# A change to a kernel

A Trainium2 kernel in raw Bass. Each change is traced through the code before it is run; then its result is given, and at the end why.

## The reference

~~~python
import numpy as np
import jax
import jax.numpy as jnp
def _softmax(x, axis=-1):
    return jax.nn.softmax(x, axis=axis)
def _gelu(x):
    return jax.nn.gelu(x, approximate=True)
def _silu(x):
    return jax.nn.silu(x)
def _sigmoid(x):
    return jax.nn.sigmoid(x)
def _layernorm(x, axis=-1, eps=1e-05):
    m = jnp.mean(x, axis=axis, keepdims=True)
    v = jnp.var(x, axis=axis, keepdims=True)
    return (x - m) / jnp.sqrt(v + eps)
def _scatter_add(tgt, idx, src, axis=0):
    return tgt.at[idx].add(src)
def _segment_sum(src, seg, n):
    return jax.ops.segment_sum(src, seg, n)
kernel_name = 'mk_sandwich_d1_jaxref_r8_bdc7f3'
def setup_inputs(seed: int=0):
    np.random.seed(seed)
    _w = jnp.asarray
    def _L0_attn_setup():
        import jax, jax.numpy as jnp
        import numpy as np
        B, T, C = (64, 32, 128)
        N_HEAD, HEAD_SIZE, KV_RANK = (16, 64, 128)
        BLOCK_SIZE = 32
        key = jax.random.key(seed)
        ks = jax.random.split(key, 5)
        HD = N_HEAD * HEAD_SIZE
        def init(k, shape):
            fan_in = shape[0]
            bound = 1.0 / np.sqrt(fan_in)
            return jax.random.uniform(k, shape, jnp.float32, -bound, bound)
        return {'x': jax.random.normal(ks[0], (B, T, C), jnp.float32), 'w_kv_down': init(ks[1], (C, KV_RANK)), 'w_kv_up': init(ks[2], (KV_RANK, 2 * HD)), 'w_q': init(ks[3], (C, HD)), 'w_out': init(ks[4], (HD, C))}
    _L0_attn_in = _L0_attn_setup()
    def _L0_ffn_setup():
        import jax, jax.numpy as jnp
        import numpy as np
        B, S, D, F, E = (1, 128, 128, 512, 8)
        EPS = 1e-05
        def _sublayer(xs, g, b, W1e, b1e, W2e, b2e):
            mu = jnp.mean(xs, axis=-1, keepdims=True)
            var = jnp.mean(jnp.square(xs - mu), axis=-1, keepdims=True)
            h = (xs - mu) * jax.lax.rsqrt(var + EPS) * g + b
            return xs + jax.nn.relu(h @ W1e.T + b1e) @ W2e.T + b2e
        key = jax.random.key(seed)
        ks = jax.random.split(key, 4)
        x = jax.random.normal(ks[0], (B, S, D), jnp.float32)
        centroids = jax.random.normal(ks[1], (E, D), jnp.float32) * 0.1
        gamma = jnp.ones((E, D), jnp.float32)
        beta = jnp.zeros((E, D), jnp.float32)
        W1 = jax.random.normal(ks[2], (E, F, D), jnp.float32) * 0.02
        b1 = jnp.zeros((E, F), jnp.float32)
        W2 = jax.random.normal(ks[3], (E, D, F), jnp.float32) * 0.02
        b2 = jnp.zeros((E, D), jnp.float32)
        return {'x': x, 'centroids': centroids, 'gamma': gamma, 'beta': beta, 'W1': W1, 'b1': b1, 'W2': W2, 'b2': b2}
    _L0_ffn_in = _L0_ffn_setup()
    _d = {'L0_attn_x': _L0_attn_in['x'], 'L0_attn_w_kv_down': _L0_attn_in['w_kv_down'], 'L0_attn_w_kv_up': _L0_attn_in['w_kv_up'], 'L0_attn_w_q': _L0_attn_in['w_q'], 'L0_attn_w_out': _L0_attn_in['w_out'], 'L0_ffn_centroids': _L0_ffn_in['centroids'], 'L0_ffn_gamma': _L0_ffn_in['gamma'], 'L0_ffn_beta': _L0_ffn_in['beta'], 'L0_ffn_W1': _L0_ffn_in['W1'], 'L0_ffn_b1': _L0_ffn_in['b1'], 'L0_ffn_W2': _L0_ffn_in['W2'], 'L0_ffn_b2': _L0_ffn_in['b2']}
    _x0 = _d['L0_attn_x']
    _d['L0_attn_x'] = jax.random.normal(jax.random.fold_in(jax.random.key(seed), 1), (32, 256, 128), dtype=_x0.dtype)
    del _x0
    return _d
def reference(L0_attn_x, L0_attn_w_kv_down, L0_attn_w_kv_up, L0_attn_w_q, L0_attn_w_out, L0_ffn_centroids, L0_ffn_gamma, L0_ffn_beta, L0_ffn_W1, L0_ffn_b1, L0_ffn_W2, L0_ffn_b2):
    def _L0_attn_ref(x, w_kv_down, w_kv_up, w_q, w_out):
        import jax, jax.numpy as jnp
        import numpy as np
        B, T, C = (64, 32, 128)
        N_HEAD, HEAD_SIZE, KV_RANK = (16, 64, 128)
        BLOCK_SIZE = 32
        Bx, Tx, Cx = x.shape
        HD = N_HEAD * HEAD_SIZE
        latent_kv = x @ w_kv_down
        kv = latent_kv @ w_kv_up
        k, v = (kv[..., :HD], kv[..., HD:])
        k = k.reshape(Bx, Tx, N_HEAD, HEAD_SIZE)
        v = v.reshape(Bx, Tx, N_HEAD, HEAD_SIZE)
        q = (x @ w_q).reshape(Bx, Tx, N_HEAD, HEAD_SIZE)
        scale = HEAD_SIZE ** (-0.5)
        att = jnp.einsum('bqhd,bkhd->bhqk', q, k) * scale
        causal = jnp.tril(jnp.ones((Tx, Tx), dtype=bool))
        att = jnp.where(causal, att, -jnp.inf)
        att = jax.nn.softmax(att, axis=-1)
        y = jnp.einsum('bhqk,bkhd->bqhd', att, v)
        y = y.reshape(Bx, Tx, HD)
        return y @ w_out
    def _L0_ffn_ref(x, centroids, gamma, beta, W1, b1, W2, b2):
        import jax, jax.numpy as jnp
        import numpy as np
        B, S, D, F, E = (1, 128, 128, 512, 8)
        EPS = 1e-05
        def _sublayer(xs, g, b, W1e, b1e, W2e, b2e):
            mu = jnp.mean(xs, axis=-1, keepdims=True)
            var = jnp.mean(jnp.square(xs - mu), axis=-1, keepdims=True)
            h = (xs - mu) * jax.lax.rsqrt(var + EPS) * g + b
            return xs + jax.nn.relu(h @ W1e.T + b1e) @ W2e.T + b2e
        feats = x.reshape(-1, x.shape[-1])
        scores = jax.lax.stop_gradient(feats @ centroids.T)
        expert = jnp.argmax(scores, axis=1)
        onehot = jax.nn.one_hot(expert, E, dtype=feats.dtype)
        alpha = jax.nn.sigmoid(jnp.sum(feats * centroids[expert], axis=-1, keepdims=True))
        ys = jax.vmap(_sublayer, in_axes=(None, 0, 0, 0, 0, 0, 0))(feats, gamma, beta, W1, b1, W2, b2)
        y = jnp.einsum('te,etd->td', onehot, ys)
        out = alpha * y + (1.0 - alpha) * feats
        return out.reshape(x.shape)
    x = L0_attn_x
    x = x + _layernorm(_L0_attn_ref(_layernorm(x, axis=-1), L0_attn_w_kv_down, L0_attn_w_kv_up, L0_attn_w_q, L0_attn_w_out), axis=-1)
    x = x + _layernorm(_L0_ffn_ref(_layernorm(x, axis=-1), L0_ffn_centroids, L0_ffn_gamma, L0_ffn_beta, L0_ffn_W1, L0_ffn_b1, L0_ffn_W2, L0_ffn_b2), axis=-1)
    return x
_drawn_inputs = setup_inputs
def setup_inputs(seed=0):
    import zlib
    import numpy as np
    out = dict(_drawn_inputs(seed))
    spreads = {'L0_ffn_gamma': (1.0, 0.6),
     'L0_ffn_beta': (0.0, 2.0),
     'L0_ffn_b1': (0.0, 0.755),
     'L0_ffn_b2': (0.0, 0.1)}
    factors = {}
    for name, (base, spread) in spreads.items():
        noise = np.random.default_rng([zlib.crc32(name.encode()), seed]).standard_normal(out[name].shape)
        drawn = base * np.exp(spread * noise) if base else spread * noise
        out[name] = jnp.asarray(drawn.astype(out[name].dtype))
    for name, factor in factors.items():
        out[name] = (out[name] * factor).astype(out[name].dtype)
    return out
~~~

## The kernel

This version passes the check below. Parts that the changes do not touch are left out, as marked.

~~~python
from contextlib import ExitStack
import concourse.bass as bass
from concourse import mybir
ALU = mybir.AluOpType
ACT = mybir.ActivationFunctionType
AX = mybir.AxisListType
F32 = mybir.dt.float32
F32R = mybir.dt.float32r
BF16 = mybir.dt.bfloat16
U32 = mybir.dt.uint32
I32 = mybir.dt.int32
P = 128
EPS = 1e-5
MASKED = -3.0e38
C_X = 128
C_GAIN = 256
C_EPS = 257
C_ID = 258
ROW = 260
NOWHERE = 1 << 20
QCOLS = ((0, P), (P, 3 * P))
def block_kernel(nc, x, wd_t, wup, wq_t, wo, cent_t, gamma_t, beta_t, ffn_w, out):
    ntok, C = x.shape
    T = 256
    NB = ntok // T
    HD = wup.shape[1] // 2
    D = 64
    NH = HD // D
    E = cent_t.shape[1]
    FB = ffn_w.shape[2] // (2 * P)
    PAIRS = NH // 2
    SLOTS = 2 * PAIRS
    ITERS = NB // 2
    PAD = 2 * T
    REGION = ntok + T
    TILES = ntok // T + E - 1
    assert C == P and PAIRS == 8 and NB % 2 == 0 and ITERS >= 2
    rows = nc.dram_tensor("routed_rows", [E * REGION + T, ROW], F32, kind="Internal").ap()
    with ExitStack() as ctx:
        def sb(name, shape, dt=F32):
            return ctx.enter_context(nc.sbuf_tensor(name, shape, dt))
        def ps(name, shape, dt=F32):
            return ctx.enter_context(nc.psum_tensor(name, shape, dt))
        def sem(name):
            return ctx.enter_context(nc.semaphore(name))
        psT = ps("psT", [P, 2, T])
        psS = ps("psS", [P, 2, 512])
        psP = ps("psP", [P, 2, 512])
        psZU = ps("psZU", [P, 2, 512])
        psZ = psZU[:, 0, :].rearrange("p (h q) -> p h q", h=2)
        psU = psZU[:, 1, :]
        psM = ps("psM", [P, 512])
        psB = (psP[:, :, 0:P], psZU[:, :, 0:P])
        psPh = psP[:, :, 0:384].rearrange("p e (n c) -> p e n c", c=64)
        psPx = psP[:, :, 384:512].rearrange("p e (t c) -> p t e c", t=2)
        def by_turn(buf):
            return buf.rearrange("p (t e c) -> p t e c", t=2, e=2)
        def by_half(buf, b):
            return buf[:, b].rearrange("p h (k e c) -> p e (h k) c", k=3, e=2)
# ... lines 60 to 70 left out
        before = sb("before", [P, P], BF16)
# ... lines 72 to 101 left out
        mv2 = sb("mv2", [P, 2, 2])
        ve2 = sb("ve2", [P, 2])
        rs2 = sb("rs2", [P, 2])
        an = sb("an", [P, 2, P])
        pay = sb("pay", [P, 2, 2, ROW])
        st3 = sb("st3", [P, 2, 6])
        mv3 = sb("mv3", [P, 2, 2])
        ve3 = sb("ve3", [P, 2])
        rs3 = sb("rs3", [P, 2])
        w3 = sb("w3", [P, 3, 2])
        rstd2 = sb("rstd2", [P, 2])
        sq2 = sb("sq2", [P, 2])
        best = sb("best", [P, 2])
        ea = sb("ea", [P, 2])
        ea1 = sb("ea1", [P, 2])
        alpha = sb("alpha", [P, 2])
        fn = sb("fn", [P, 2, P])
        ft = sb("ft", [P, T])
        hitr = sb("hitr", [P, 2, E])
        oh = sb("oh", [P, 2, E], BF16)
        base = sb("base", [P, 2, E])
        dsel = sb("dsel", [P, 2, E])
        dst = sb("dst", [P, 2, 2], U32)
        idf = sb("idf", [P, 2, 2])
        two_t = sb("two_t", [P, 2])
        wd_s = sb("wd_s", [P, P])
        wup_s = sb("wup_s", [P, 2 * HD])
        wq_s = sb("wq_s", [P, HD // P, P])
        wo_s = sb("wo_s", [P, HD // P, P])
        v_t = sb("v_t", [P, HD // P, P])
        names = """w_loaded q_loaded o_loaded ffnw_loaded ones_ready ident_ready consts_ready k_done k_hi_done q_done q_hi_done qk_split v_done v_copied b_done b_hi_done b_split
            bias_done bias_added weights_ready
            x_loaded xr_loaded st1_done mv1_done ve1_done rs1_done xn_ready xk_hi_done xn_tr xt_hi_done x_split xk_split
            t_ready t_hi_done t_split s_ready nmax_ready probs_ready rinv_ready norm_ready pt_ready p_hi_done p_split
            z_ready z_hi_done z_split u_done u_copied a_tr st2_done mv2_done ve2_done rs2_done a_norm x1_ready
            st3_done mv3_done r3_steps f_ready f_tr ft_ready scored argmax_steps onehot_ready ranked dest_steps
            dest_ready rows_written row_done nn_stored exp_done alpha_steps gain_steps gain_ready"""
        S = {n: sem(n) for n in names.split()}
        FU = 8
        regb = sb("regb", [P, E])
        padr = sb("padr", [P, PAD // P, ROW])
        cnt = sb("cnt", [P, E])
        cnti = sb("cnti", [P, 2, E], I32)
        ends = sb("ends", [P, E], I32)
        ntile = sb("ntile", [P, E])
        csum = sb("csum", [P, 3, E])
        tix = sb("tix", [P, TILES])
        tixi = sb("tixi", [P, TILES], I32)
        past = sb("past", [P, TILES, E])
        pastn = sb("pastn", [P, TILES, E])
        texp = sb("texp", [P, TILES])
        tpre = sb("tpre", [P, TILES])
        trow = sb("trow", [P, 3, TILES])
        table = sb("table", [P, TILES, 2], I32)
        fin = softmax[:].rearrange("p a k -> p (a k)")[:, 0:FU * 2 * ROW].rearrange("p (f t c) -> p f t c", f=FU, t=2)
        gg, on = xin, xres
        res = wq_s[:].rearrange("p (n t) c -> p n t c", t=2)
        ids = sb("ids", [P, 4, 2], U32)
        nt_hi, nt_lo = xt_hi, xt_lo
        w1 = sb("w1", [P, E, 2, FB * P], F32R)
        w1st = p_both[:].rearrange("p m b h k -> p (m b h k)")[:, 0:4 * FB * P].rearrange(
            "p (b m f) -> p b m f", b=2, m=2)
        B2 = W2 + FB * P
        b1st = sb("b1st", [P, 4, FB])
        b2row = sb("b2row", [P, E, P], F32R)
        picks = sb("picks", [P, P], F32R)
        assert 2 * HD == 2 * FB * T and HD // P == 2 * FB
        hid = wup_s[:].rearrange("p (b j t) -> p b j t", b=2, j=FB)
        gst = sb("gst", [P, 2, 6])
        carry = sb("carry", [P, 1])
        gmv = sb("gmv", [P, 2, 2, 2])
        gsd = sb("gsd", [P, 2, 2])
        grs = sb("grs", [P, 2, 2])
        for n in """pads_ready pad_stored ends_ready table_steps table_ready w1_hi_done w1_split w1st_ready b1st_ready
            b2_turned b2_hi_done b2_split
            nt_hi_done nt_ready relu_a relu_d n_tr h_done y_done g_steps gmv_ready gsd_ready
            grs_ready on_ready res_ready ids_ready""".split():
            S[n] = sem(n)
        f_loaded = [sem(f"f_loaded{i}") for i in range(FU)]
        stored = [sem(f"stored{i}") for i in range(FU)]
        psH = psS[:].rearrange("p b (j t) -> p (b j) t", j=2)
        psN, psY = psU, (psT, psZ)
        def hinted_loop(eng, first, end):
            return nc.Fori(first, end, engines=bass.OrderedEngineSet([eng.engine]), hint_back_edge=True)
        def ffn_phases(eng, slot):
            rest = TILES % FU
            for s in range(FU):
                slot(0, 0, s, lambda lag: s >= lag)
            with hinted_loop(eng, 1, TILES // FU) as it:
                m0 = eng.snap(it * FU)
                n0 = eng.snap(it * 16)
                for s in range(FU):
                    slot(m0, n0, s, lambda lag: True)
            n = TILES // FU
            for s in range(FU):
                slot(n * FU, n * 16, s, lambda lag: s - lag < rest)
            for s in range(rest + 5 - FU):
                slot((n + 1) * FU, (n + 1) * 16, s, lambda lag: s + FU - lag < rest)
        def pad(eng, experts):
            eng.wait_ge(S["ends_ready"], 1)
            for e in experts:
                row = eng.value_load(ends[0:1, e:e + 1], min_val=0, max_val=(e + 1) * REGION - PAD)
                eng.dma_start(rows[bass.ds(row, PAD), :].rearrange("(t p) c -> p t c", p=P),
                              padr[:]).then_inc(S["pad_stored"], 16)
        def ffn_sp(sp):
            sp.wait_ge(S["table_ready"], 1)
            def slot(m0, n0, s, live):
                if not live(0):
                    return
                if live(FU):
                    sp.wait_ge(S["res_ready"], m0 + s - 7)
                    sp.wait_ge(S["ids_ready"], m0 + s - 7)
                row = sp.value_load(table[0:1, bass.ds(m0 + s, 1), 0], min_val=0, max_val=E * REGION)
                if s == 0 and not live(FU):
                    sp.wait_ge(S["z_ready"], PAIRS * NB)
                    sp.wait_ge(S["rows_written"], 16 + 32 * NB)
                    sp.wait_ge(S["pad_stored"], 16 * E)
                sp.dma_start(fin[:, s], rows[bass.ds(row, T), :].rearrange("(t p) c -> p t c", p=P)
                             ).then_inc(f_loaded[s], 16)
            ffn_phases(sp, slot)
        def ffn_pe(pe):
            mm = nc.tensor.matmul
            pe.wait_ge(S["table_ready"], 1)
            pe.wait_ge(S["b2_split"], 1)
            def slot(m0, n0, s, live):
                if live(0):
                    pe.wait_ge(f_loaded[s], n0 + 16)
                    if live(1):
                        pe.wait_ge(S["nt_ready"], m0 + s)
                    for t in range(2):
                        last = nc.tensor.transpose(psN[:, t * P:(t + 1) * P], fin[:, s, t, 0:P], ident[:])
                    last.then_inc(S["n_tr"], 1)
                if live(2):
                    e = pe.value_load(table[0:1, bass.ds(m0 + s - 2, 1), 1], min_val=0, max_val=E - 1)
                if live(1):
                    pe.wait_ge(S["nt_ready"], m0 + s)
                    pe.wait_ge(S["w1st_ready"], m0 + s)
                    if live(2):
                        pe.wait_ge(S["relu_a"], m0 + s - 1)
                        pe.wait_ge(S["relu_d"], m0 + s - 1)
                    b = (s - 1) % 2
                    for j in range(FB):
                        for n, (m, nt) in enumerate(((1, nt_hi), (0, nt_lo), (0, nt_hi))):
# ... lines 245 to 247 left out
                if live(2):
# ... lines 249 to 252 left out
                    for t in range(2):
                        y = psY[s % 2][:, t, 0:P]
                        mm(y, picks[:], b2row[:, bass.ds(e, 1), :].rearrange("p a c -> p (a c)"), start=True, stop=False)
                        for j in range(FB):
                            a = W2 + j * P
                            last = mm(y, hid[:, s % 2, j, t * P:(t + 1) * P],
                                      wx[:, bass.ds(e, 1), a:a + P].rearrange("p a c -> p (a c)"),
                                      start=False, stop=(j == FB - 1))
                    last.then_inc(S["y_done"], 1)
            ffn_phases(pe, slot)
        def ffn_act(act):
# ... lines 264 to 267 left out
            def slot(m0, n0, s, live):
# ... lines 269 to 274 left out
                if live(4):
                    b, sf = s % 2, (s - 4) % FU
                    act.wait_ge(S["gmv_ready"], m0 + s - 3)
                    for t in range(2):
                        last = nc.scalar.activation(gsd[:, b, t:t + 1], gmv[:, b, t, 1:2], ACT.Sqrt,
                                                    bias=fin[:, sf, t, C_EPS:C_EPS + 1])
                    last.then_inc(S["gsd_ready"], 1)
                if live(0):
                    e = act.value_load(table[0:1, bass.ds(m0 + s, 1), 1], min_val=0, max_val=E - 1)
                    if live(2):
                        act.wait_ge(S["h_done"], m0 + s - 1)
                    cp(w1st[:, s % 2].rearrange("p m f -> p (m f)"),
                       w1[:, bass.ds(e, 1)].rearrange("p a m f -> p (a m f)")).then_inc(S["w1st_ready"], 1)
                if live(1):
                    act.wait_ge(S["h_done"], m0 + s)
# ... lines 290 to 296 left out
                if live(0):
                    if live(4):
                        act.wait_ge(S["relu_d"], m0 + s - 3)
                    cp(b1st[:, s % 4, :], wx[:, bass.ds(e, 1), B1:W2].rearrange("p a c -> p (a c)")
                       ).then_inc(S["b1st_ready"], 1)
            ffn_phases(act, slot)
        def ffn_dve(dve):
            v = nc.vector
            k = [0]
            def link(ins):
                k[0] += 1
                ins.then_inc(S["table_steps"], 1)
                dve.wait_ge(S["table_steps"], k[0])
# ... lines 310 to 326 left out
            link(v.tensor_scalar(trow[:, 1, :], trow[:, 0, :], float(T), None, ALU.mult))
            link(v.scalar_tensor_tensor(trow[:, 2, :], texp[:], float(REGION), trow[:, 1, :], ALU.mult, ALU.add))
            v.tensor_scalar(table[:, :, 0], trow[:, 2, :], float(E * REGION), None, ALU.min)
            v.tensor_scalar(table[:, :, 1], texp[:], float(E - 1), None, ALU.min).then_inc(S["table_ready"], 1)
            def slot(m0, n0, s, live):
# ... lines 332 to 337 left out
                if live(3):
# ... lines 339 to 343 left out
                    for t in range(2):
                        last = v.scalar_tensor_tensor(gg[:, b, t, :], psY[b][:, t, 0:P], fin[:, sf, t, C_GAIN:C_GAIN + 1],
                                                      fin[:, sf, t, 0:P], ALU.mult, ALU.add)
                    last.then_inc(S["g_steps"], 1)
# ... lines 348 to 377 left out
        def ffn_pool(pool):
            g = nc.gpsimd
            def slot(m0, n0, s, live):
                if live(4):
                    m, b, c, sf = m0 + s - 4, s % 2, s % 4, (s - 4) % FU
                    pool.wait_ge(S["on_ready"], m + 1)
                    if live(8):
                        pool.wait_ge(stored[s], n0 + n0)
                    g.tensor_tensor(res[:, c], on[:, b], fin[:, sf, :, C_X:C_X + P], ALU.add).then_inc(S["res_ready"], 1)
                    g.tensor_copy(ids[:, c, :], fin[:, sf, :, C_ID].bitcast(U32)).then_inc(S["ids_ready"], 1)
                if live(5):
                    m5, c5 = m0 + s - 5, (s - 5) % 4
                    wait_apart(pool, S["res_ready"], m5 + 1)
                    pool.wait_ge(S["ids_ready"], m5 + 1)
                    for t in range(2):
                        g.indirect_dma_start(out, bass.IndirectOffsetOnAxis(ap=ids[:, c5, t:t + 1], axis=0),
                                             res[:, c5, t, :], None, bounds_check=ntok - 1,
                                             oob_is_err=False).then_inc(stored[(s - 5) % FU], 16)
# ... lines 396 to 398 left out
        FFN = {"sp": ffn_sp, "pe": ffn_pe, "act": ffn_act, "dve": ffn_dve, "pool": ffn_pool}
        block = ctx.enter_context(nc.Block())
        def wait_apart(eng, what, value):
            if not isinstance(value, int):
                eng.compute_val(value)
            eng.wait_ge(S["x_loaded"], 16)
            eng.wait_ge(what, value)
        B_SLOTS = HD // P // 2
        def setup_slot(s, live):
            return s < B_SLOTS and not live(s + 1)
        def phases(eng, slot):
            for s in range(SLOTS):
                slot(0, 0, s, lambda lag: s >= lag, lambda d: s // PAIRS >= d)
            if ITERS > 2:
                with hinted_loop(eng, 1, ITERS - 1) as it:
                    g0 = eng.snap(it * SLOTS)
                    b0 = eng.snap(it * 2)
                    for s in range(SLOTS):
                        slot(g0, b0, s, lambda lag: True, lambda d: True)
            for s in range(SLOTS):
                slot((ITERS - 1) * SLOTS, NB - 2, s, lambda lag: True,
                     lambda d: s // PAIRS - d < 2)
            for s in range(SLOTS):
                slot(ITERS * SLOTS, NB, s, lambda lag: s < lag, lambda d: s // PAIRS < d)
        @block.sync
        def _(sp):
            def load_x(buf, bpar, b, done):
                src = x[bass.ds(b * T, T), :].rearrange("(t p) c -> p t c", p=P)
                sp.dma_start(buf[:, bpar], src).then_inc(done, 16)
            load_x(xin, 0, 0, S["x_loaded"])
            for dst_, src in ((wd_s[:], wd_t), (wup_s[:], wup)):
                sp.dma_start(dst_, src).then_inc(S["w_loaded"], 16)
            sp.dma_start(wq_s[:], wq_t).then_inc(S["q_loaded"], 16)
            sp.dma_start(wo_s[:], wo).then_inc(S["o_loaded"], 16)
            sp.wait_ge(S["x_loaded"], 16)
            load_x(xin, 1, 1, S["x_loaded"])
            for dst_, src in ((cent[:], cent_t), (gam[:], gamma_t), (bet[:], beta_t),
                              (wx[:, 0:E // 2], ffn_w[:, 0:E // 2]), (wx[:, E // 2:], ffn_w[:, E // 2:])):
                sp.dma_start(dst_, src).then_inc(S["ffnw_loaded"], 16)
            def slot(g0, b0, s, live, live_b):
                r, db = s % PAIRS, s // PAIRS
                if r == 0 and live_b(-2):
                    sp.wait_ge(S["xn_ready"], b0 + db + 1)
                    sp.wait_ge(S["x_loaded"], 16 * (b0 + db + 2))
                    load_x(xin, db, b0 + db + 2, S["x_loaded"])
                if r == 3 and live_b(1):
                    if live_b(2):
                        sp.wait_ge(S["x1_ready"], b0 + db - 1)
                    load_x(xres, (db - 1) % 2, b0 + db - 1, S["xr_loaded"])
                if not live(0) and s == 6:
                    pad(sp, range(0, E // 2))
            phases(sp, slot)
            FFN["sp"](sp)
        @block.tensor
        def _(pe):
            mm = nc.tensor.matmul
            pe.wait_ge(S["ones_ready"], 1)
            for _ in range(44):
                mm(psM[:, 0:P], onesb[:], onesb[:], start=True, stop=True)
            pe.wait_ge(S["w_loaded"], 32)
            for n in range(2):
                mm(psS[:, n, :], wd_s[:], wup_s[:, n * 512:(n + 1) * 512], start=True, stop=True
                   ).then_inc(S["k_done"], 1)
            pe.wait_ge(S["q_loaded"], 16)
            pe.wait_ge(S["ident_ready"], 1)
            for j in range(HD // P):
                last = nc.tensor.transpose(psP[:, j // 4, (j % 4) * P:(j % 4 + 1) * P], wq_s[:, j, :], ident[:])
                if j % 4 == 3:
                    last.then_inc(S["q_done"], 1)
            def values():
                for j in range(HD // P):
                    last = mm(psZU[:, j // 4, (j % 4) * P:(j % 4 + 1) * P], wup_s[:, HD + j * P:HD + (j + 1) * P],
                              wd_s[:], start=True, stop=True)
                    if j % 4 == 3:
                        last.then_inc(S["v_done"], 1)
                pe.wait_ge(S["o_loaded"], 16)
            def head_matrices(j):
                pe.wait_ge(S["v_copied"], j // 4 + 1)
                if j < 2:
                    pe.wait_ge(S["qk_split"], 4)
                    pe.wait_ge(S["v_copied"], 2)
                else:
                    pe.wait_ge(S["b_split"], j - 1)
                for e in range(2):
                    h = slice(64 * e, 64 * e + 64)
                    last = mm(psB[j % 2][:, e, :], v_t[h, j, :], wo_s[h, j, :], start=True, stop=True)
                last.then_inc(S["b_done"], 1)
            def turn_x():
                for t in range(2):
                    last = nc.tensor.transpose(psM[:, t * P:(t + 1) * P], xn[:, t, :], ident[:])
                last.then_inc(S["xn_tr"], 1)
            def turn_halves(src, done):
                for t in range(2):
                    for e in range(2):
                        half = slice(64 * e, 64 * e + 64)
                        last = nc.tensor.transpose(psPx[:, t, e, :], src[half, t, :], ident[half, half])
                last.then_inc(done, 1)
# ... lines 496 to 498 left out
            def first_bias(experts):
                for e in experts:
                    for j in range(FB):
                        last = mm(psT[:, 0, e * FB + j:e * FB + j + 1], wx[:, e, j * P:(j + 1) * P], bet[:, e:e + 1],
                                  start=True, stop=True)
                last.then_inc(S["bias_done"], 1)
            def scores(tb):
                for q, (a, z) in enumerate(QCOLS):
                    for n, (qq, kk) in enumerate(((t_lo, t_hi), (t_hi, t_lo), (t_hi, t_hi))):
                        for e in range(2):
                            h = slice(64 * e, 64 * e + 64)
                            last = mm(psS[:, e, a:z], qq[h, tb, 0, q * P:(q + 1) * P], kk[h, tb, 1, 0:z - a],
                                      start=(n == 0), stop=(n == 2))
                            if q == 1 and n == 2:
                                last.then_inc(S["s_ready"], 1)
            def slot(g0, b0, s, live, live_b):
                r, db = s % PAIRS, s // PAIRS
                if live(0):
# ... lines 517 to 524 left out
                    last.then_inc(S["t_ready"], 1)
                if s == B_SLOTS and not live(s + 1):
                    pe.wait_ge(S["b_split"], HD // P)
                if live(4):
                    freed = g0 + s - 4
                    turned = b0 + db + 2
                    routed = b0 + db - 1
                    if not isinstance(freed, int):
                        pe.compute_val(freed)
                        pe.compute_val(turned)
# ... lines 535 to 586 left out
                if live(6):
# ... lines 588 to 597 left out
                    last.then_inc(S["u_done"], 1)
                if s == SLOTS - 1 and not live_b(2):
                    pe.wait_ge(S["ffnw_loaded"], 5 * 16)
                if not live(0) and 1 <= s <= E // 2:
                    first_bias(range(s - 1, s))
                if not live(0) and s == 7:
                    first_bias(range(E // 2, E))
                if not live(0) and s == 4:
                    pe.wait_ge(S["nmax_ready"], 2 * PAIRS * NB)
                    for e in range(E):
                        last = mm(psS[:, e // 4, (e % 4) * P:(e % 4 + 1) * P],
                                  wx[:, e, B2:B2 + 1].broadcast_to([P, P]), ident[:], start=True, stop=True)
                    last.then_inc(S["b2_turned"], 1)
                if s == 1 and not live(2):
                    pe.wait_ge(S["xn_ready"], 2)
                    turn_x()
                if r == 3 and live_b(2) and not live(0):
                    pe.wait_ge(S["f_ready"], b0 + db - 1)
                    pe.wait_ge(S["a_norm"], b0 + db - 1)
# ... lines 617 to 637 left out
        def _(act):
# ... lines 639 to 643 left out
            def query_top(n):
                act.wait_ge(S["q_done"], n + 1)
                nc.scalar.activation(qk_hi[:, 4 * n:4 * n + 4, 0, :], psP[:, n, :].rearrange("p (j c) -> p j c", j=4),
                                     ACT.Copy, scale=float(D) ** -0.5).then_inc(S["q_hi_done"], 1)
            query_top(0)
            def values_copy():
                for n in range(2):
                    act.wait_ge(S["v_done"], n + 1)
                    cp(v_t[:, 4 * n:4 * n + 4, :].rearrange("p j c -> p (j c)"), psZU[:, n, :]
                       ).then_inc(S["v_copied"], 1)
            def matrices_top(j):
                act.wait_ge(S["b_done"], j + 1)
                cp(b_hi[:, 2 * j:2 * j + 2, :], psB[j % 2]).then_inc(S["b_hi_done"], 1)
            def xt_top(par):
                cp(xt_hi[:, par, :], psM[:, 0:T]).then_inc(S["xt_hi_done"], 1)
            act.wait_ge(S["xn_tr"], 1)
            xt_top(0)
            query_top(1)
            def slot(g0, b0, s, live, live_b):
                r, db = s % PAIRS, s // PAIRS
                def exps(h, lag):
                    pb = (s - lag) % 4
                    act.wait_ge(S["nmax_ready"], 2 * (g0 + s - lag) + 1 + h)
                    for q, (a, z) in enumerate(QCOLS):
                        last = nc.scalar.activation(prob[:, pb, h, a:z], nscore[:, (s - lag) % 2, h, a:z], ACT.Exp,
                                                    bias=nmax[:, pb, h, q:q + 1], scale=-1.0,
                                                    accum_out=rsum[:, pb, h, q:q + 1])
                    last.then_inc(S["probs_ready"], 1)
                if not live(0) and 1 <= s <= E:
                    act.wait_ge(S["ffnw_loaded"], 5 * 16)
                    nc.scalar.activation(w1[:, s - 1, 0, :], wx[:, s - 1, 0:FB * P], ACT.Copy,
                                         scale=gam[:, s - 1:s]).then_inc(S["w1_hi_done"], 1)
                if s == 2 and not live(3):
                    act.wait_ge(S["xn_tr"], 2)
                    xt_top(1)
                if r == 4 and live_b(2) and not live(0):
                    act.wait_ge(S["f_tr"], b0 + db - 1)
                    cp(ft[:], psM[:, 0:T]).then_inc(S["ft_ready"], 1)
                if r == 6 and live_b(1):
                    act.wait_ge(S["u_done"], PAIRS * (b0 + db))
                    if live_b(2):
                        act.wait_ge(S["a_tr"], b0 + db - 1)
                    cp(at[:], psU[:, 0:T]).then_inc(S["u_copied"], 1)
                if not live(0) and s == 6:
                    pad(act, range(E // 2, E))
                if not live(0) and s == 5:
                    act.wait_ge(S["b2_turned"], 1)
                    for n in range(2):
                        last = cp(b2row[:, 4 * n:4 * n + 4, :].rearrange("p e c -> p (e c)"), psS[:, n, :])
                    last.then_inc(S["b2_hi_done"], 1)
                if live(0):
                    act.wait_ge(S["t_ready"], g0 + s + 1)
                    if live(2):
                        act.wait_ge(S["s_ready"], 2 * (g0 + s - 1))
                    cp(t_hi[:, s % 2], psT[:]).then_inc(S["t_hi_done"], 1)
                if live(4):
                    act.wait_ge(S["pt_ready"], 2 * (g0 + s - 3))
                    if r == 2 and live_b(-1):
                        act.wait_ge(S["xn_tr"], b0 + db + 2)
                        if live_b(1):
                            act.wait_ge(S["s_ready"], 2 * PAIRS * (b0 + db))
                    if r == 4 and live_b(2):
                        act.wait_ge(S["f_tr"], b0 + db - 1)
                    if live(6):
                        act.wait_ge(S["z_ready"], g0 + s - 5)
                    if r == 2 and live_b(-1):
                        cp(by_turn(xt_hi[:, (db + 1) % 2, :]), psPx).then_inc(S["xt_hi_done"], 1)
                    if r == 4 and live_b(2):
                        cp(by_turn(ft[:]), psPx).then_inc(S["ft_ready"], 1)
                    cp(by_half(p_hi, s % 2), psPh).then_inc(S["p_hi_done"], 1)
                if setup_slot(s, live):
                    if s == 0:
                        values_copy()
                    matrices_top(2 * s)
                    matrices_top(2 * s + 1)
                if live(2):
                    exps(1, 2)
                if live(1):
                    exps(0, 1)
                if r == 5 and live_b(2):
                    act.wait_ge(S["argmax_steps"], 3 * (b0 + db) - 5)
                    nc.scalar.activation(ea[:], best[:], ACT.Exp, scale=-1.0).then_inc(S["exp_done"], 1)
                if live(5):
                    act.wait_ge(S["z_ready"], g0 + s - 4)
                    if live(7):
# ... lines 729 to 733 left out
        def _(dve):
            v = nc.vector
            def stats(src, st, st_done):
                for t in range(2):
                    last = v.bn_stats(st[:, t, :], src(t))
                last.then_inc(st_done, 1)
            def aggregate(st, mv, st_done, mv_done, n):
                wait_apart(dve, st_done, n)
                for t in range(2):
                    last = v.bn_aggr(mv[:, t, :], st[:, t, :])
                last.then_inc(mv_done, 1)
            def normalise(dst_, src, mv, rs, done):
                for t in range(2):
                    last = v.tensor_scalar(dst_(t), src(t), mv[:, t, 0:1], rs(t), ALU.subtract, ALU.mult)
                last.then_inc(done, 1)
            def prep_stats(par, n):
                dve.wait_ge(S["x_loaded"], 16 * n)
                stats(lambda t: xin[:, par, t, :], st1, S["st1_done"])
            def prep_turned(par, n):
                dve.wait_ge(S["xt_hi_done"], n)
                v.tensor_tensor(xt_lo[:, par, :], psM[:, 0:T], xt_hi[:, par, :].bitcast(F32),
                                ALU.subtract).then_inc(S["x_split"], 1)
# ... lines 756 to 758 left out
            def key_rest(n):
                dve.wait_ge(S["k_hi_done"], n + 1)
                hi = qk_hi[:, 4 * n:4 * n + 4, 1, :].bitcast(F32)
                v.tensor_tensor(qk_lo[:, 4 * n:4 * n + 4, 1, :], psS[:, n, :].rearrange("p (j c) -> p j c", j=4), hi,
                                ALU.subtract).then_inc(S["qk_split"], 1)
            def query_rest(n):
                dve.wait_ge(S["q_hi_done"], n + 1)
                hi = qk_hi[:, 4 * n:4 * n + 4, 0, :].bitcast(F32)
                v.scalar_tensor_tensor(qk_lo[:, 4 * n:4 * n + 4, 0, :],
                                       psP[:, n, :].rearrange("p (j c) -> p j c", j=4), float(D) ** -0.5, hi,
                                       ALU.mult, ALU.subtract).then_inc(S["qk_split"], 1)
# ... lines 770 to 774 left out
            def matrices_rest(j):
                dve.wait_ge(S["b_hi_done"], j + 1)
                v.tensor_tensor(b_lo[:, 2 * j:2 * j + 2, :], psB[j % 2], b_hi[:, 2 * j:2 * j + 2, :].bitcast(F32),
                                ALU.subtract).then_inc(S["b_split"], 1)
# ... lines 779 to 791 left out
                def score_max(h):
                    p1, n1 = (s - 1) % 4, (s - 1) % 2
                    wait_apart(dve, S["s_ready"], 2 * (g0 + s - 1) + 1 + h)
                    for q, (a, z) in enumerate(QCOLS):
                        last = v.tensor_tensor_reduce(nscore[:, n1, h, a:z], psS[:, h, a:z], mask[:, a:z],
                                                      -1.0, -MASKED, ALU.add, ALU.min, nmax[:, p1, h, q:q + 1])
                    last.then_inc(S["nmax_ready"], 1)
# ... lines 799 to 825 left out
            def route(b0, s, live_b, k):
                r, db = s % PAIRS, s // PAIRS
                if r not in (5, 6) or not live_b(2):
                    return
                n = b0 + db - 2
# ... lines 831 to 851 left out
                else:
# ... lines 853 to 860 left out
                    elif k == 4:
                        dve.wait_ge(S["dest_steps"], 2 * n + 2)
                        v.tensor_reduce(dst[:, db, :], dsel[:], AX.X, ALU.max).then_inc(S["dest_ready"], 1)
                        if db == 0 and not live_b(0):
                            v.tensor_copy(ends[:], base[:, 1 - db, :]).then_inc(S["ends_ready"], 1)
            def misc_early(g0, b0, s, live, live_b):
                r, db = s % PAIRS, s // PAIRS
                if not live(0) and 1 <= s <= E:
                    dve.wait_ge(S["w1_hi_done"], s)
                    v.scalar_tensor_tensor(w1[:, s - 1, 1, :], wx[:, s - 1, 0:FB * P], gam[:, s - 1:s],
                                           w1[:, s - 1, 0, :].bitcast(F32), ALU.mult,
                                           ALU.subtract).then_inc(S["w1_split"], 1)
                if not live(0) and s == 6:
                    dve.wait_ge(S["b2_hi_done"], 1)
                    low = slice(P // 2, P)
                    v.tensor_tensor(picks[:], ident[:, 0:1].broadcast_to([P, P]),
                                    ident[:, P // 2:P // 2 + 1].broadcast_to([P, P]), ALU.add)
                    v.tensor_tensor(b2row[low].rearrange("p e c -> p (e c)"), psS[low].rearrange("p n k -> p (n k)"),
                                    b2row[low].rearrange("p e c -> p (e c)").bitcast(F32),
                                    ALU.subtract).then_inc(S["b2_split"], 1)
                if not live(0) and s == 9:
                    dve.wait_ge(S["bias_done"], E // 2 + 1)
                    b1v = wx[:, :, B1:W2]
                    v.tensor_tensor(b1v, psT[:, 0, 0:E * FB].rearrange("p (e j) -> p e j", e=E), b1v,
                                    ALU.add).then_inc(S["bias_added"], 1)
                if r == 2 and live_b(2):
                    aggregate(st3, mv3, S["st3_done"], S["mv3_done"], b0 + db - 1)
                if s == 2 and not live(3):
                    prep_turned(1, 2)
                if r == 3 and live_b(-2):
# ... lines 891 to 900 left out
            def misc_late(g0, b0, s, live, live_b):
                r, db = s % PAIRS, s // PAIRS
                if r == 0 and live_b(2):
                    n = b0 + db - 1
                    dve.wait_ge(S["rs2_done"], n)
                    normalise(lambda t: an[:, t, :], lambda t: psM[:, t * P:(t + 1) * P], mv2,
                              lambda t: rs2[:, t:t + 1], S["a_norm"])
                if r == 0 and not live(s + 1) and not live_b(1):
                    prep_stats(1, 2)
                    aggregate(st1, mv1, S["st1_done"], S["mv1_done"], 2)
                if r == 1 and live_b(2):
                    n = b0 + db - 1
                    dve.wait_ge(S["x1_ready"], n)
                    stats(lambda t: pay[:, db, t, C_X:C_X + P], st3, S["st3_done"])
                if r == 4 and live_b(-2):
                    aggregate(st1, mv1, S["st1_done"], S["mv1_done"], b0 + db + 3)
# ... lines 917 to 922 left out
        def _(pool):
            g = nc.gpsimd
            def inv_sqrt(dst_, ve, src, mv_done, ve_done, done, n):
                pool.wait_ge(mv_done, n)
                g.tensor_tensor(ve[:], src, eps_t[:], ALU.add).then_inc(ve_done, 1)
                pool.wait_ge(ve_done, n)
                g.tensor_tensor(dst_, ve[:], neg_half[:], ALU.pow).then_inc(done, 1)
            def prep_split(par, n):
                wait_apart(pool, S["xn_ready"], n)
                g.tensor_copy(xk_hi[:, par], xn[:]).then_inc(S["xk_hi_done"], 1)
                pool.wait_ge(S["xk_hi_done"], n)
                g.tensor_tensor(xk_lo[:, par], xn[:], xk_hi[:, par].bitcast(F32),
                                ALU.subtract).then_inc(S["xk_split"], 1)
            steps = ctx.enter_context(nc.semaphore("const_steps"))
            nst = [0]
            def step(ins):
                nst[0] += 1
                ins.then_inc(steps, 1)
                pool.wait_ge(steps, nst[0])
            g.memset(onesb[:], 1.0).then_inc(S["ones_ready"], 1)
            step(g.memset(neg_half[:], -0.5))
            step(g.memset(eps_t[:], EPS))
            step(g.memset(ident[:], 0.0))
            g.affine_select(ident[:], ident[:], [[-1, P]], ALU.not_equal, 1.0, base=0,
                            channel_multiplier=1).then_inc(S["ident_ready"], 1)
            step(g.memset(mask[:], 0.0))
            for a in (0, T):
                step(g.affine_select(mask[:, a:a + P], mask[:, a:a + P], [[-1, P]], ALU.is_ge, MASKED, base=0,
                                     channel_multiplier=1))
            pool.wait_ge(S["ones_ready"], 1)
            step(g.affine_select(before[:], onesb[:], [[1, P]], ALU.is_gt, 0.0, base=0, channel_multiplier=-1))
            step(g.iota(iota_i[:], [[-1, E]], base=E, channel_multiplier=0))
            step(g.tensor_copy(rev_e[:], iota_i[:]))
            step(g.iota(iota_i[:], [[REGION, E]], base=0, channel_multiplier=0))
            step(g.tensor_copy(base[:, 0, :], iota_i[:]))
            step(g.tensor_copy(regb[:], iota_i[:]))
            step(g.iota(tixi[:], [[1, TILES]], base=0, channel_multiplier=0))
            step(g.tensor_copy(tix[:], tixi[:]))
            inv_sqrt(rs1[:], ve1, mv1[:, :, 1], S["mv1_done"], S["ve1_done"], S["rs1_done"], 1)
            step(g.memset(padr[:], 0.0))
            step(g.memset(padr[:, :, C_EPS:C_EPS + 1], EPS))
            g.memset(padr[:, :, C_ID:C_ID + 1].bitcast(U32), NOWHERE).then_inc(S["pads_ready"], 1)
            step(g.iota(iota_i[:, 0:2], [[P, 2]], base=0, channel_multiplier=1))
            step(g.tensor_copy(idf[:, 0, :], iota_i[:, 0:2]))
            step(g.memset(two_t[:], float(T)))
            step(g.tensor_tensor(idf[:, 1, :], idf[:, 0, :], two_t[:], ALU.add))
            g.memset(two_t[:], float(2 * T)).then_inc(S["consts_ready"], 1)
            pool.wait_ge(S["pads_ready"], 1)
            pool.dma_start(rows[E * REGION:E * REGION + T, :].rearrange("(t p) c -> p t c", p=P),
                           padr[:, 0:2]).then_inc(S["rows_written"], 16)
            prep_split(0, 1)
            def normalise(dst_, src, mv, rs, done):
                for t in range(2):
                    last = g.tensor_scalar(dst_(t), src(t), mv[:, t, 0:1], rs(t), ALU.subtract, ALU.mult)
                last.then_inc(done, 1)
            def prep_rstd(n):
                inv_sqrt(rs1[:], ve1, mv1[:, :, 1], S["mv1_done"], S["ve1_done"], S["rs1_done"], n)
            def prep_norm(par, n):
                wait_apart(pool, S["rs1_done"], n)
                pool.wait_ge(S["xk_split"], n - 1)
                normalise(lambda t: xn[:, t, :], lambda t: xin[:, par, t, :], mv1,
                          lambda t: rs1[:, t:t + 1], S["xn_ready"])
            def slot(g0, b0, s, live, live_b):
                r, db = s % PAIRS, s // PAIRS
                if r == 0 and not live(s + 1) and not live_b(1):
                    prep_rstd(2)
                    prep_norm(1, 2)
                if r == 0 and live_b(2):
                    inv_sqrt(rs2[:], ve2, mv2[:, :, 1], S["mv2_done"], S["ve2_done"], S["rs2_done"], b0 + db - 1)
                if r == 1 and live_b(2):
                    n = b0 + db - 1
                    pool.wait_ge(S["a_norm"], n)
                    pool.wait_ge(S["xr_loaded"], 16 * n)
                    g.tensor_tensor(pay[:, db, :, C_X:C_X + P], an[:], xres[:, db], ALU.add).then_inc(S["x1_ready"], 1)
                k = [6 * (b0 + db - 2) + (0 if r == 2 else 2)]
                def link(ins):
                    k[0] = k[0] + 1
                    ins.then_inc(S["r3_steps"], 1)
                    pool.wait_ge(S["r3_steps"], k[0])
                if r == 2 and live_b(2):
                    n = b0 + db - 2
                    pool.wait_ge(S["mv3_done"], n + 1)
                    link(g.tensor_tensor(ve3[:], mv3[:, :, 1], eps_t[:], ALU.add))
                    g.tensor_tensor(rs3[:], ve3[:], neg_half[:], ALU.pow).then_inc(S["r3_steps"], 1)
                    wait_apart(pool, S["r3_steps"], 6 * n + 2)
                    normalise(lambda t: fn[:, t, :], lambda t: pay[:, db, t, C_X:C_X + P], mv3,
                              lambda t: rs3[:, t:t + 1], S["f_ready"])
                if r == 3 and live_b(2):
                    pool.wait_ge(S["rows_written"], 16 + 32 * (b0 + db - 2))
# ... lines 1012 to 1015 left out
                if r == 4 and live_b(2):
# ... lines 1017 to 1021 left out
                    pool.wait_ge(S["gain_steps"], 2 * n - 1)
                    g.tensor_tensor(pay[:, db, :, C_EPS], sq2[:], eps_t[:], ALU.mult).then_inc(S["gain_steps"], 1)
                if r == 5 and live_b(2):
                    g.tensor_copy(pay[:, db, :, C_ID].bitcast(U32), idf[:, db, :]).then_inc(S["row_done"], 1)
                    pool.wait_ge(S["row_done"], b0 + db - 1)
                    g.tensor_tensor(idf[:, db, :], idf[:, db, :], two_t[:], ALU.add)
# ... lines 1028 to 1033 left out
                if r == 6 and live_b(2):
                    n = b0 + db - 1
                    pool.wait_ge(S["alpha_steps"], 2 * n)
                    g.tensor_tensor(pay[:, db, :, C_GAIN], rstd2[:], alpha[:], ALU.mult).then_inc(S["gain_ready"], 1)
                if r == 7 and live_b(2):
                    if not live(0) and db == 1:
                        pool.wait_ge(S["pad_stored"], 16 * E)
                    n = b0 + db - 1
# ... lines 1042 to 1046 left out
                    for t in range(2):
                        g.indirect_dma_start(rows, bass.IndirectOffsetOnAxis(ap=dst[:, db, t:t + 1], axis=0),
                                             pay[:, db, t, :], None).then_inc(S["rows_written"], 16)
                if live(2):
# ... lines 1051 to 1060 left out
def kernel(L0_attn_x, L0_attn_w_kv_down, L0_attn_w_kv_up, L0_attn_w_q, L0_attn_w_out, L0_ffn_centroids,
# ... lines 1062 to 1066 left out
    C = shape[-1]
    HD = L0_attn_w_q.shape[1]
    E, F, _ = L0_ffn_W1.shape
# ... lines 1070 to 1087 left out
    args = [nc.dram_tensor(k, a.shape, mybir.dt.from_np(a.dtype), kind="ExternalInput").ap()
            for k, a in arrays.items()]
    out = nc.dram_tensor("out", arrays["x"].shape, F32, kind="ExternalOutput").ap()
# ... lines 1091 to 1094 left out
~~~

## The check

Each version is built for the chip and then run in the instruction-level simulator with its race detector on. The run must end, and the outputs must be finite and agree with the reference within bounds. A version can fail by a data race, a semaphore race, a deadlock, NaN or inf, wrong values, a read of memory that it has not written, or a refusal by the build. The simulator fills memory that was never written with NaN and refuses most reads of bytes that still belong to an earlier tile.

## Change 1, to the kernel above

~~~diff
--- before.py
+++ after.py
@@ -12,10 +12,10 @@
 P = 128
 EPS = 1e-5
 MASKED = -3.0e38
-C_X = 128
-C_GAIN = 256
-C_EPS = 257
-C_ID = 258
+C_GAIN = 128
+C_EPS = 129
+C_ID = 130
+C_X = 132
 ROW = 260
 NOWHERE = 1 << 20
 QCOLS = ((0, P), (P, 3 * P))
@@ -139,7 +139,7 @@
         S = {n: sem(n) for n in names.split()}
         FU = 8
         regb = sb("regb", [P, E])
-        padr = sb("padr", [P, PAD // P, ROW])
+        padr = sb("padr", [P, PAD // P, C_X])
         cnt = sb("cnt", [P, E])
         cnti = sb("cnti", [P, 2, E], I32)
         ends = sb("ends", [P, E], I32)
@@ -201,7 +201,7 @@
             eng.wait_ge(S["ends_ready"], 1)
             for e in experts:
                 row = eng.value_load(ends[0:1, e:e + 1], min_val=0, max_val=(e + 1) * REGION - PAD)
-                eng.dma_start(rows[bass.ds(row, PAD), :].rearrange("(t p) c -> p t c", p=P),
+                eng.dma_start(rows[bass.ds(row, PAD), 0:C_X].rearrange("(t p) c -> p t c", p=P),
                               padr[:]).then_inc(S["pad_stored"], 16)
         def ffn_sp(sp):
             sp.wait_ge(S["table_ready"], 1)
@@ -968,7 +968,7 @@
             step(g.tensor_tensor(idf[:, 1, :], idf[:, 0, :], two_t[:], ALU.add))
             g.memset(two_t[:], float(2 * T)).then_inc(S["consts_ready"], 1)
             pool.wait_ge(S["pads_ready"], 1)
-            pool.dma_start(rows[E * REGION:E * REGION + T, :].rearrange("(t p) c -> p t c", p=P),
+            pool.dma_start(rows[E * REGION:E * REGION + T, 0:C_X].rearrange("(t p) c -> p t c", p=P),
                            padr[:, 0:2]).then_inc(S["rows_written"], 16)
             prep_split(0, 1)
             def normalise(dst_, src, mv, rs, done):
~~~

### Trace

1. The hunks in order.
- Constants: C_GAIN 256→128, C_EPS 257→129, C_ID 258→130, C_X 128→132, with ROW still 260. The normalised feature stays at 0:128 and x moves to 132:260. Column 131 is now the spare one. This touches `pay`, `padr`, `rows` and `fin`.
- `padr`: [P, 4, 260] becomes [P, 4, 132], so it shrinks.
- `pad()`: the destination becomes `rows[bass.ds(row, PAD), 0:C_X]`. Its semaphore `pad_stored` is unchanged.
- Pool tail store: the destination becomes `rows[E*REGION:E*REGION+T, 0:C_X]`, source `padr[:, 0:2]`. Its semaphore `rows_written` is unchanged.

2. Do the fields overlap? Feature 0..127, gain 128, eps 129, id 130, spare 131, x 132..259. The slice `C_X:C_X + P` ends at 260, which equals ROW. All elements are 4 bytes, so every start is aligned, and `C_ID` bitcast to U32 keeps its size. Printed uses go through the names. Some writers of `pay` are left out (parts of slot and route), so a literal column there cannot be ruled out, and none is assumed.

3. Do the DMA shapes agree? In `pad()` the destination is 512 rows by 132, rearranged to [128, 4, 132], and the source is [128, 4, 132]. In the tail store both sides are [128, 2, 132]. Each destination row is a contiguous run of 528 bytes with pitch 1040, and the partitions come from dim 0. Both are legal. The descriptor count stays small: 512 rows over 16 engines.

4. Is `padr` fully written before it is read? `memset(padr[:], 0.0)` covers all 132 columns. Then EPS goes to 129 and NOWHERE to 130. `step` waits between the first two memsets, and the last increments `pads_ready`. Pool waits `pads_ready` before the tail store. SP and ACT wait `ends_ready`. The memsets precede `prep_split(0, 1)` in Pool's stream, and the routing that leads to `ends_ready` needs later Pool work. With column 130 inside 132, each field a pad row needs for gain, eps and id is present. `padr` closes.

5. Is the order between pads and scatters kept? ntok is 8192, so NB = 32, REGION = 8448 and TILES = 39. `ends` is copied at drain db = 0 from `base[:, 1 - db, :]`, before the last block's rows are scattered. For db = 1 Pool waits `pad_stored` at 16*E = 128, then scatters the last block's 256 rows with all 260 columns. A row that receives a token therefore has its x. SP waits `rows_written` 16+32*32 = 1040 and `pad_stored` 128 before its first load. The increments and waits are the same as before, so no new race.

6. Who writes columns 132:260 of a row that holds no token? Before the change, `pad()` wrote zeros over the whole row. Now `pad()` stops at column 131. The scatter `indirect_dma_start(rows, ...)` writes only token rows. The tail store also stops at 131. `rows` is an Internal DRAM tensor with no initialiser. No printed line writes those columns, so they keep the simulator's NaN.

7. Are those rows loaded? SP does `sp.dma_start(fin[:, s], rows[bass.ds(row, T), :]...)`, which is 256 rows by all 260 columns. An expert with, for example, 1000 tokens uses four tiles covering 1024 rows, and the last 24 are pad rows. All eight counts being multiples of 256 is not plausible. Independently, TILES is 39: if all counts were multiples, 32 tiles would be used and 7 would go to the clamp `float(E * REGION)`, row 67584, where all 256 rows are pads. The sum of ceilings is at most 39, so partial tiles or clamped tiles exist on every input. The NaN is loaded on every run.

8. Does it spread through the feed-forward work? PE transposes `fin[:, s, t, 0:P]`, which is zero for a pad row. DVE's `gg` uses psY, column 128 (zero gain) and 0:P, so it is finite. ACT's Sqrt takes `C_EPS` = 129 as bias, holding 1e-5, so it is finite. Partitions and tokens do not mix through x. `on` stays finite as far as the printed lines show.

9. Where is x read? Pool: `g.tensor_tensor(res[:, c], on[:, b], fin[:, sf, :, C_X:C_X + P], ALU.add)`. For a first trip that has a pad row, for example m = 3 at s = 7, sf = 3, c = 3: `res[p, 3, t, :]` = finite + NaN = NaN for the pad partitions. This is arithmetic on never-written bytes, and its result is non-finite.

10. Does the NaN reach the output? `ids` gets column 130 = 1<<20, above `bounds_check=ntok - 1` = 8191, with `oob_is_err=False`, so the row is dropped. Real tokens have their own x, so `out` would be finite and correct. On silicon the value would be harmless. The check, however, also counts NaN met on the way, and step 9 produces one in an executed instruction.

11. Would the load itself be refused earlier as an unwritten read? The spare column offers a comparison: no printed line writes the spare column of `pay`, yet the scatter and the load move whole rows. Lines that could write it are left out, so this is only a hint that plain moves of NaN bytes are tolerated. If so, the first complaint falls on Pool's add.

12. Space: `padr` falls by 4*128*4 = 2048 bytes per partition, so nothing grows. Semaphore counts and value_load bounds are untouched.

13. Weighing: layout, shapes and ordering hold. The one fault is that pad rows lack x, SP loads them, and Pool adds them to `on`, certain on every schedule. The final output is protected by the dropped index, which leaves room for a pass if intermediate NaN goes unexamined. A report on the unwritten DRAM read is the other alternative. The forecast is NaN on the way, at the `res` addition.

Verdict before the run: it produces NaN or inf (chance of passing: 27 in 100).

### Result

The version produced NaN or inf.

~~~text
NonfiniteError: routed_rows has 640 nan elements, 0.9615384615384616%
~~~

## Trying a fix

Steps 6 and 7 name the fault. The loaded tile has 256 * 260 = 66560 elements, and 640 / 66560 is the printed 0.9615%: likely five pad rows times 128 unwritten x columns. The check stopped at this read of `routed_rows`, before step 9's add.

~~~diff
--- before.py
+++ after.py
@@ -204,4 +204,6 @@
                 eng.dma_start(rows[bass.ds(row, PAD), 0:C_X].rearrange("(t p) c -> p t c", p=P),
                               padr[:]).then_inc(S["pad_stored"], 16)
+                eng.dma_start(rows[bass.ds(row, PAD), C_X:ROW].rearrange("(t p) c -> p t c", p=P),
+                              padr[:, :, 0:P]).then_inc(S["pad_stored"], 16)
         def ffn_sp(sp):
             sp.wait_ge(S["table_ready"], 1)
@@ -216,5 +218,5 @@
                     sp.wait_ge(S["z_ready"], PAIRS * NB)
                     sp.wait_ge(S["rows_written"], 16 + 32 * NB)
-                    sp.wait_ge(S["pad_stored"], 16 * E)
+                    sp.wait_ge(S["pad_stored"], 32 * E + 16)
                 sp.dma_start(fin[:, s], rows[bass.ds(row, T), :].rearrange("(t p) c -> p t c", p=P)
                              ).then_inc(f_loaded[s], 16)
@@ -971,4 +973,6 @@
             pool.dma_start(rows[E * REGION:E * REGION + T, 0:C_X].rearrange("(t p) c -> p t c", p=P),
                            padr[:, 0:2]).then_inc(S["rows_written"], 16)
+            pool.dma_start(rows[E * REGION:E * REGION + T, C_X:ROW].rearrange("(t p) c -> p t c", p=P),
+                           padr[:, 0:2, 0:P]).then_inc(S["pad_stored"], 16)
             prep_split(0, 1)
             def normalise(dst_, src, mv, rs, done):
@@ -1038,5 +1042,5 @@
                 if r == 7 and live_b(2):
                     if not live(0) and db == 1:
-                        pool.wait_ge(S["pad_stored"], 16 * E)
+                        pool.wait_ge(S["pad_stored"], 32 * E + 16)
                     n = b0 + db - 1
                     wait_apart(pool, S["dest_ready"], n)
~~~

Zeros from columns 0:128 of the narrow `padr` fill x in all pad rows and the tail. The new tail store counts on `pad_stored`, so `rows_written` keeps its counts; both printed waits become 32 * 8 + 16 = 272, the full total. The paired stores touch disjoint columns. The risks are a race check that judges whole row spans and a left-out wait on `pad_stored`; both seem less likely than a pass. Chance of passing: 85 in 100.

The patched version stopped with an error in the simulator.

~~~text
RuntimeError: Attempt to update semaphore #175 pad_stored but it's being used by a software dma
~~~

### A second try, on top of the first

The first cause stands, but its patch fell short: it broke a rule on semaphores before the cure could be tested. The message says that `pad_stored` was being used by a software DMA when another update came. The patch made Pool's new tail store, a software DMA issued by `pool.dma_start`, increment `pad_stored`. The stores in `pad()`, issued from SP and ACT and so hardware DMAs, increment the same semaphore later, after `ends_ready`; likely the first of them was refused. A repair can use a separate semaphore for the tail's x columns. `rows_written` is already a software one, but adding 16 to it would shift every count waited for, some of them perhaps in left-out lines. A new `tail_stored` reaches 16, SP waits for it before its first load, and both `pad_stored` waits fall to 32 * E, which is 256.

~~~diff
--- before.py
+++ after.py
@@ -176,5 +176,5 @@
             b2_turned b2_hi_done b2_split
             nt_hi_done nt_ready relu_a relu_d n_tr h_done y_done g_steps gmv_ready gsd_ready
-            grs_ready on_ready res_ready ids_ready""".split():
+            grs_ready on_ready res_ready ids_ready tail_stored""".split():
             S[n] = sem(n)
         f_loaded = [sem(f"f_loaded{i}") for i in range(FU)]
@@ -218,5 +218,6 @@
                     sp.wait_ge(S["z_ready"], PAIRS * NB)
                     sp.wait_ge(S["rows_written"], 16 + 32 * NB)
-                    sp.wait_ge(S["pad_stored"], 32 * E + 16)
+                    sp.wait_ge(S["pad_stored"], 32 * E)
+                    sp.wait_ge(S["tail_stored"], 16)
                 sp.dma_start(fin[:, s], rows[bass.ds(row, T), :].rearrange("(t p) c -> p t c", p=P)
                              ).then_inc(f_loaded[s], 16)
@@ -974,5 +975,5 @@
                            padr[:, 0:2]).then_inc(S["rows_written"], 16)
             pool.dma_start(rows[E * REGION:E * REGION + T, C_X:ROW].rearrange("(t p) c -> p t c", p=P),
-                           padr[:, 0:2, 0:P]).then_inc(S["pad_stored"], 16)
+                           padr[:, 0:2, 0:P]).then_inc(S["tail_stored"], 16)
             prep_split(0, 1)
             def normalise(dst_, src, mv, rs, done):
@@ -1042,5 +1043,5 @@
                 if r == 7 and live_b(2):
                     if not live(0) and db == 1:
-                        pool.wait_ge(S["pad_stored"], 32 * E + 16)
+                        pool.wait_ge(S["pad_stored"], 32 * E)
                     n = b0 + db - 1
                     wait_apart(pool, S["dest_ready"], n)
~~~

`pad_stored` is again raised only by SP and ACT, sixteen stores of 16 each, and `tail_stored` only by Pool. Every pad row still gets x from zeroed columns, and SP waits for both sets before it loads. One more semaphore should fit. The remaining risk is that the paired stores, interleaved by columns over the same rows, could be judged as a race. Chance of passing: 87 in 100.

The patched version passed the check.

The pass confirms that writing x in pad rows removes the NaN, and that the paired stores, interleaved by columns, raise no race; the patched version was not run on a chip. It cures the fault and keeps the new layout and the narrow `padr`. It gives up the narrowed stores to `rows`: each pad row is again written over all 260 columns, now by two stores. The run does not test the tail's new store alone.

## Why change 1 failed

The deciding rule is the stated check: memory that was never written holds NaN, and the report shows that the source of a load is tested for it. Before the change every row of `pad()` and of the tail store was written over its whole width, so x was zero there.

The first try met a second rule, shown by its message: in this simulator a semaphore in use by a software DMA, issued by Pool, takes no update from another kind of source. In the original kernel `pad_stored` was raised by SP and ACT stores and `rows_written` by Pool's, and `tail_stored` keeps that separation.

By the printed code a chip would not be harmed by the NaN: a pad row's x enters only `res`, and its id 1<<20 exceeds `bounds_check=ntok - 1`, so with `oob_is_err=False` that row is dropped. By the same lines the patch's added stores change nothing in `out`; what they end is the load of never-written columns. The failing version was not run on a chip.

The trace in hindsight. Step 6 decided it, and step 7's certainty that pad rows are loaded is borne out. Step 6 is loose in saying that `pad()` wrote zeros over the whole row, since step 4 lists EPS and NOWHERE in it; the x columns were zero, which is what counts. Step 9 follows x through the code correctly, but steps 10, 11 and 13 place the report wrongly. Step 10 takes the NaN to be met in an executed add, while the report names the load's source, which comes before it. Step 11 says "the first complaint falls on Pool's add" and step 13 repeats it as "at the `res` addition"; the message names `routed_rows`, not `res` or `fin`. Step 11 also offers the spare column as "a hint that plain moves of NaN bytes are tolerated". The load was refused, and the count leaves no NaN for column 131 of the tile's token rows, so left-out lines likely write it. Step 13's doubt about a pass is settled: the check does object, although the dropped index protects the output.

To carry over. When a change narrows a fill of padding rows in DRAM, compare the columns written with the columns every later load moves; here this checker tested the DMA load of the never-written columns itself, though the rows' results are dropped.
